# A change to a kernel

A Trainium2 kernel in raw Bass. Each change is traced through the code before it is run; then its result is given, and at the end why.

## The inputs

The reference program's inputs, by name, type and shape:

~~~text
x: float32 [8, 128, 512]
ctx_4096: float32 [8, 128, 512]
mask_BxSxS2_bk0: bool [8, 128, 128]
mask_BxSxS2_ff0: float32 [8, 128, 128]
L0_xattn_position_bias: float32 [32, 128, 128]
L0_xattn_ln_weight: float32 [512]
L0_xattn_w_q: float32 [4096, 512]
L0_xattn_w_k: float32 [4096, 512]
L0_xattn_w_v: float32 [4096, 512]
L0_xattn_w_out: float32 [512, 4096]
L0_ffn_W_org: float32 [512, 512]
L0_ffn_lora_down: float32 [8, 512, 64]
L0_ffn_lora_up: float32 [8, 64, 512]
L0_ffn_lora_keys: float32 [8, 128]
L0_ffn_Wq: float32 [128, 512]
L1_xattn_Wq: float32 [512, 512]
L1_xattn_Wk: float32 [512, 128]
L1_xattn_Wv: float32 [512, 128]
L1_xattn_Wo: float32 [512, 512]
L1_ffn_Wq: float32 [64, 512]
L1_ffn_Wr: float32 [48, 64]
L1_ffn_aux_keys: float32 [128, 64]
L1_ffn_aux_values: float32 [128, 512]
L1_ffn_Wvd: float32 [32, 512]
L1_ffn_Wvu: float32 [512, 32]
L1_ffn_Wu1: float32 [128, 512]
L1_ffn_bu1: float32 [128]
L1_ffn_Wu2: float32 [1, 128]
L1_ffn_bu2: float32 [1]
L1_ffn_gate_w1: float32 []
L1_ffn_gate_bias: float32 []
L1_ffn_log_rel: float32 [128]
L2_xattn_conv_w: float32 [1, 2, 7]
L2_xattn_bn_gamma: float32 [1]
L2_xattn_bn_beta: float32 [1]
L2_ffn_W_base: float32 [512, 512]
L2_ffn_b_base: float32 [512]
L2_ffn_W_router: float32 [8, 512]
L2_ffn_lora_A: float32 [8, 16, 512]
L2_ffn_lora_B: float32 [8, 512, 16]
L3_xattn_wq: float32 [512, 4096]
L3_xattn_wk: float32 [512, 1024]
L3_xattn_wv: float32 [512, 1024]
L3_xattn_wo: float32 [4096, 512]
L3_ffn_route_w: float32 [8, 512]
L3_ffn_A: float32 [8, 16, 512]
L3_ffn_Bw: float32 [8, 512, 16]
~~~

## The kernel

This version passes the check below. Parts that the changes do not touch are left out, as marked.

~~~python
import numpy as np
import concourse.bass as bass
from concourse import mybir
from contextlib import ExitStack
F32 = mybir.dt.float32
F32R = mybir.dt.float32r
U8 = mybir.dt.uint8
ALU = mybir.AluOpType
ACT = mybir.ActivationFunctionType
AX = mybir.AxisListType
P = 128
B = 8
D = 512
DC = D // P
T = B * P
BH = B // 2
HALF = BH * P
# ... lines 18 to 20 left out
def wait(eng, sem, value):
    if not (isinstance(value, int) and value <= 0):
        eng.wait_ge(sem, value)
def product(pe, out, lhs, rhs, start, stop):
    if len(lhs) == 1:
        return pe.matmul(out, lhs[0], rhs[0], start=start, stop=stop)
    pe.matmul(out, lhs[0], rhs[0], start=start, stop=False)
    pe.matmul(out, lhs[0], rhs[1], start=False, stop=False)
    return pe.matmul(out, lhs[1], rhs[0], start=False, stop=stop)
def as_f32(ap):
    return ap.bitcast(F32)
class Core:
    def __init__(self, nc, ctx):
        self.nc, self.ctx = nc, ctx
        self.held = []
        self.x = self.sb(ctx, "x", [P, B, D])
        self.ident = self.sb(ctx, "ident", [P, P])
        self.neg_half = self.sb(ctx, "neg_half", [P, B])
        self.stats = self.sb(ctx, "stats", [P, B, 6])
        self.mv = self.sb(ctx, "mv", [P, B, 2])
# ... lines 41 to 47 stand in the diff
        self.var_done = self.sem("var_done")
        self.rstd_done = self.sem("rstd_done")
# ... lines 50 to 55 left out
    def hold_first(self, ctx):
        self.cin = self.pair(ctx, "ctx", [P, DC, T])
    def hold_kv(self, ctx):
        self.l1_wkv = self.pair(ctx, "l1_wkv", [P, DC, 2 * P])
        self.l1_kv_split = self.sem("l1_kv_split")
    def hold_second(self, ctx):
        self.cin2 = self.pair(ctx, "ctx2", [P, DC, T])
        self.ctx2_split = self.sem("ctx2_split")
    def statistics(self, dve, b):
        dve.bn_stats(self.stats[:, b, :], self.x[:, b, :]).then_inc(self.stats_done, 1)
    def sb(self, ctx, name, shape, dt=F32):
        return ctx.enter_context(self.nc.sbuf_tensor(name, shape, dt))
    def pair(self, ctx, name, shape):
        return (self.sb(ctx, name + "_hi", shape, F32R), self.sb(ctx, name + "_lo", shape, F32R))
    def sem(self, name):
        handle = self.nc.alloc_semaphore(name=name)
        self.held.append(handle)
        return handle
# ... lines 74 to 78 left out
def norm_stage(core, xn, xt, loads, act_first=None, pool_then=None, act_then=None, dve_then=None):
    nc, n, n_split = core.nc, core.norms, core.split_norms
    core.norms += 1
    split = isinstance(xt, tuple)
    core.split_norms += split
    with nc.Block() as block:
# ... lines 85 to 88 left out
        def _(dve):
# ... lines 90 to 95 left out
            for b in range(B):
                dve.tensor_scalar(xn[:, b, :], core.x[:, b, :], core.mv[:, b, 0:1], core.rstd[:, b:b + 1],
# ... lines 98 to 151 left out
def l0_attention(core, dram):
    nc, x, bank = core.nc, core.x, core.bank
    with ExitStack() as ctx:
        sb = lambda name, shape, dt=F32: core.sb(ctx, "l0x_" + name, shape, dt)
        pair = lambda name, shape: core.pair(ctx, "l0x_" + name, shape)
        sem = lambda name: core.sem("l0x_" + name)
        qin = pair("qin", [P, DC, T])
        cin = core.cin
        w_qk = [pair("w_qk0", [P, 2, DC, P]), pair("w_qk1", [P, 2, DC, P])]
        w_v = pair("w_v", [P, DC, 2 * P])
        w_o = pair("w_o", [P, 2, D])
# ... lines 163 to 166 left out
        probs_t = sb("probs_t", [P, B, P])
# ... lines 168 to 170 left out
        top, row_sum, inv_sum = sb("top", [P, B]), sb("row_sum", [P, B]), sb("inv_sum", [P, B])
        idle = sb("idle", [P, 1])
        work, top8 = sb("work", [P, TPT, P]), sb("top8", [P, TPT, 8])
        var2, r2, shift = sb("var2", [P, B]), sb("r2", [P, B]), sb("shift", [P, B])
# ... lines 175 to 182 left out
        probs = [sb("probs0", [P, B, P]), sb("probs1", [P, B, P])]
# ... lines 184 to 199 left out
        exp_done, sum_ok, inv_done, probs_ready = sem("exp_done"), sem("sum_ok"), sem("inv_done"), sem("probs_ready")
        t_full, t_act, t_dve = sem("t_full"), sem("t_act"), sem("t_dve")
# ... lines 202 to 215 left out
        def turns(body, eng):
            body(0, True, False)
            with eng.Fori(1, N - 1) as t:
                body(t, False, False)
            body(N - 1, False, True)
        with nc.Block() as block:
            @block.sync
            def _(sp):
# ... lines 224 to 252 left out
                def turn(t, first, last):
# ... lines 254 to 277 left out
                def split_low(i, raw, w, hi, ready):
                    f = flat4 if len(raw.shape) == 4 else flat
                    pool.wait_ge(hi, i + 1)
                    pool.tensor_tensor(f(w[1]), f(raw), as_f32(f(w[0])), ALU.subtract).then_inc(ready, 1)
# ... lines 282 to 371 left out
                def scores(h, needed):
                    pe.wait_ge(ring_drained, needed)
                    wait(pe, scores_read, 2 * h)
                    for half in range(2):
                        for y in range(BH):
                            t = slice((half * BH + y) * P, (half * BH + y + 1) * P)
                            mm = product(pe, bank[4 + half][:, y * P:(y + 1) * P], [q[:, t]], [k[:, t]], True, True)
                        mm.then_inc(scores_full, 1)
                def transpose_probs(h, j):
                    pe.wait_ge(probs_ready, h + 1)
                    wait(pe, h_drained, 2 * h)
                    for half in range(2):
                        for y in range(BH):
                            mm = pe.transpose(bank[6 + half][:, y * P:(y + 1) * P], probs[j][:, half * BH + y, :],
                                              core.ident[:, :])
                        mm.then_inc(t_full, 1)
                def weigh_values(h, v, j):
                    for half in range(2):
                        pe.wait_ge((t_act, t_dve)[half], h + 1)
                        for y in range(BH):
                            b = half * BH + y
                            mm = product(pe, bank[6 + half][:, y * P:(y + 1) * P], [v[:, b, j * P:(j + 1) * P]],
                                         [probs_t[:, b, :]], True, True)
                        mm.then_inc(h_full, 1)
                def project_out(i, at):
                    pe.wait_ge(o_ready, i + 1)
                    pe.wait_ge(h_drained, 4 * i + 4)
                    for b in range(B):
                        wait(pe, ring_drained, at + b - 3)
                        for j in range(2):
                            mm = product(pe, bank[b % 4][:, :], [heads[s][:, j, b * P:(b + 1) * P] for s in range(2)],
                                         [w_o[s][:, j, :] for s in range(2)], j == 0, j == 1)
                        mm.then_inc(ring_full, 1)
# ... lines 405 to 479 left out
                def copy_probs(h):
                    act.wait_ge(t_full, 2 * h + 1)
                    act.activation(probs_t[:, 0:BH, :], bank[6][:, :].rearrange("p (b n) -> p b n", b=BH), ACT.Copy
                                   ).then_inc(t_act, 1)
# ... lines 484 to 543 left out
            def _(dve):
# ... lines 545 to 572 left out
                def copy_probs(h):
                    dve.wait_ge(t_full, 2 * h + 2)
                    dve.tensor_copy(probs_t[:, BH:B, :], bank[7][:, :].rearrange("p (b n) -> p b n", b=BH)
                                    ).then_inc(t_dve, 1)
# ... lines 577 to 582 left out
                def add_out(at, b):
                    dve.wait_ge(ring_full, at + b + 1)
                    dve.tensor_tensor(x[:, b, :], x[:, b, :], bank[b % 4][:, :], ALU.add).then_inc(ring_drained, 1)
# ... lines 586 to 684 left out
                def turn(t, first, last):
# ... lines 686 to 703 left out
def l0_ffn(core, dram):
    nc, x, bank = core.nc, core.x, core.bank
    E, R, EC = 8, 64, 4
    with ExitStack() as ctx:
        sb = lambda name, shape, dt=F32: core.sb(ctx, "l0f_" + name, shape, dt)
        sem = lambda name: core.sem("l0f_" + name)
        pair = lambda name, shape: core.pair(ctx, "l0f_" + name, shape)
        xn, xt = sb("xn", [P, B, D]), pair("xt", [P, DC, T])
        w_q, keys = pair("w_q", [P, DC, P]), sb("keys", [P, E])
# ... lines 713 to 717 left out
        top, total, inv = sb("top", [B, 1]), sb("total", [B, 1]), sb("inv", [B, 1])
# ... lines 719 to 752 left out
        scores_full, top_done, exp_done, inv_done = sem("scores_full"), sem("top_done"), sem("exp_done"), sem("inv_done")
# ... lines 754 to 756 left out
        scale = 1.0 / float(np.sqrt(P))
        with nc.Block() as block:
# ... lines 759 to 819 left out
            def _(act):
# ... lines 821 to 823 left out
                act.activation(query[:, :], query_parts[:, :], ACT.Copy, scale=1.0 / P).then_inc(query_done, 1)
                act.wait_ge(top_done, 1)
                act.activation(exps[:, :], bank[3][0:B, 0:E], ACT.Exp, bias=top[:, :], scale=scale,
                               accum_out=total[:, :]).then_inc(exp_done, 1)
# ... lines 828 to 830 left out
            def _(dve):
                for half in range(2):
                    dve.wait_ge(query_full, half + 1)
                    dve.tensor_reduce(query_parts[:, half * BH:(half + 1) * BH],
                                      bank[half][:, :].rearrange("p (b t) -> p b t", b=BH), AX.X, ALU.add
                                      ).then_inc(parts_done, 1)
                dve.wait_ge(scores_full, 1)
                dve.tensor_reduce(top[:, :], bank[3][0:B, 0:E], AX.X, ALU.max).then_inc(raw_done, 1)
                dve.wait_ge(raw_done, 1)
                dve.tensor_scalar(top[:, :], top[:, :], -scale, None, ALU.mult).then_inc(top_done, 1)
                dve.wait_ge(exp_done, 1)
                dve.reciprocal(inv[:, :], total[:, :]).then_inc(inv_done, 1)
                dve.wait_ge(inv_done, 1)
                dve.tensor_scalar(coef, exps[:, :].rearrange("b (e o) -> b e o", o=1).to_broadcast([B, E, R]),
                                  inv[:, 0:1], None, ALU.mult).then_inc(coef_done, 1)
# ... lines 846 to 849 left out
                for n in range(8):
                    j, half = n // 2, n % 2
                    dve.wait_ge(ring_full, n + 1)
                    dve.tensor_tensor(h[0][:, j, half * HALF:(half + 1) * HALF].rearrange("p (b t) -> p b t", b=BH),
                                      bank[4 + n % 4][:, :].rearrange("p (b t) -> p b t", b=BH),
                                      coef_t[:, j, half * BH:(half + 1) * BH].rearrange("p (b o) -> p b o", o=1)
                                      .to_broadcast([P, BH, P]), ALU.mult).then_inc(h_hi, 1)
                    dve.wait_ge(h_hi, n + 1)
                    for y in range(BH):
                        b = half * BH + y
                        last = dve.scalar_tensor_tensor(
                            h[1][:, j, b * P:(b + 1) * P], bank[4 + n % 4][:, y * P:(y + 1) * P], coef_t[:, j, b:b + 1],
                            as_f32(h[0][:, j, b * P:(b + 1) * P]), ALU.mult, ALU.subtract)
                    last.then_inc(ring_drained, 1)
                for b in range(B):
                    dve.wait_ge(ring_full, 8 + b + 1)
                    dve.tensor_tensor(x[:, b, :], x[:, b, :], bank[4 + b % 4][:, :], ALU.add).then_inc(ring_drained, 1)
                    dve.wait_ge(ring_drained, 8 + b + 1)
# ... lines 868 to 875 stand in the diff
    core.norms += 1
    with ExitStack() as ctx:
# ... lines 878 to 915 stand in the diff
                sp.dma_start(raw[:, :, :], dram["L1x_wq"]).then_inc(raw_loaded, 16)
                sp.wait_ge(w_ready, 1)
                sp.wait_ge(raw_loaded, 16)
# ... lines 919 to 925 stand in the diff
                                   pattern=[[-HD, KV]], channel_multiplier=1).then_inc(made, 1)
# ... lines 927 to 981 stand in the diff
                    mm.then_inc(core.xt_full, 1)
                pe.wait_ge(w_ready, 1)
                for half in range(2):
                    pe.wait_ge(core.xt_copied, B * n_norm + (half + 1) * BH)
                    for g in range(G):
                        for c in range(DC):
# ... lines 988 to 1061 stand in the diff
                act.activation(w_q[0][:, :, :], raw[:, :, :], ACT.Copy).then_inc(w_hi, 1)
# ... lines 1063 to 1068 stand in the diff
                                   bank[xt_bank(b)][:, :].rearrange("p (c t) -> p c t", c=DC), ACT.Copy).then_inc(xt_hi, 1)
                act.wait_ge(raw_loaded, 32)
                act.activation(w_o[0][:, :, :], raw[:, :, :], ACT.Copy).then_inc(w_hi, 1)
# ... lines 1072 to 1102 stand in the diff
                dve.wait_ge(core.mv_done, B * (n_norm + 1))
                dve.tensor_scalar_add(core.var_eps[:, :], core.mv[:, :, 1], EPS).then_inc(core.var_done, 1)
                for half in range(2):
                    dve.wait_ge(kt_hi, half + 1)
                    dve.tensor_tensor(kt[1][:, half_of(half)], bank[half][:, :], as_f32(kt[0][:, half_of(half)]),
                                      ALU.subtract).then_inc(kt_done, 1)
                dve.wait_ge(core.rstd_done, n_norm + 1)
# ... lines 1110 to 1120 stand in the diff
                                      bank[xt_bank(b)][:, :].rearrange("p (c t) -> p c t", c=DC),
                                      as_f32(xt[0][:, :, b * P:(b + 1) * P]), ALU.subtract).then_inc(core.xt_copied, 1)
# ... lines 1123 to 1187 stand in the diff
    TAU_LOW, TAU_HIGH, EARLY_EXIT = 0.5, 2.0, 0.05
    TAKEN = -3e38
    GELU = float(np.sqrt(2.0 / np.pi))
    with ExitStack() as ctx:
        sb = lambda name, shape, dt=F32: core.sb(ctx, "l1f_" + name, shape, dt)
        sem = lambda name: core.sem("l1f_" + name)
        xn, xt = sb("xn", [P, B, D]), sb("xt", [P, DC, T])
        w_q, w_r, keys = sb("w_q", [P, DC, BOT]), sb("w_r", [BOT, RD]), sb("keys", [BOT, SLOTS])
# ... lines 1196 to 1199 left out
        ones = sb("ones", [P, P])
# ... lines 1201 to 1204 left out
        top8, top, total = sb("top8", [P, B, TOPK]), sb("top", [P, B]), sb("total", [P, B])
# ... lines 1206 to 1208 left out
        names = (("L1f_wq", w_q), ("L1f_wr", w_r), ("L1f_keys", keys), ("L1f_values", values), ("L1f_wvd", w_vd),
                 ("L1f_wvu", w_vu), ("L1f_wu1", w_u1), ("L1f_wu2", w_u2), ("L1f_consts", consts), ("L1f_log_rel", log_rel))
        def loads(sp):
            for name, t in names:
                sp.dma_start(t[tuple(slice(None) for _ in t.shape)], dram[name]).then_inc(loaded, 16)
        norm_stage(core, xn, xt, loads)
        small_full, small_done, table_full, table_done = (sem("small_full"), sem("small_done"), sem("table_full"),
                                                          sem("table_done"))
        q_full, q_done, rq_full, rq_done = sem("q_full"), sem("q_done"), sem("rq_full"), sem("rq_done")
# ... lines 1218 to 1221 left out
        attn_step, top_done, exp_done = sem("attn_step"), sem("top_done"), sem("exp_done")
        t_full, t_done, aux_full, aux_read = sem("t_full"), sem("t_done"), sem("aux_full"), sem("aux_read")
# ... lines 1224 to 1227 left out
        with nc.Block() as block:
            @block.gpsimd
            def _(pool):
                pool.memset(ones[:, :], 1.0).then_inc(ones_done, 1)
                for b in range(B):
                    pool.tensor_tensor(x[:, b, :], x[:, b, :], xn[:, b, :], ALU.add).then_inc(y_added, 1)
# ... lines 1234 to 1398 left out
def l2_attention(core, dram):
    nc, x, bank = core.nc, core.x, core.bank
# ... lines 1401 to 1404 left out
    with ExitStack() as ctx:
        sb = lambda name, shape, dt=F32: core.sb(ctx, "l2x_" + name, shape, dt)
        sem = lambda name: core.sem("l2x_" + name)
        xn, xt = sb("xn", [P, B, D]), sb("xt", [P, DC, T])
# ... lines 1409 to 1416 left out
        small_loaded, made, const_done = sem("small_loaded"), sem("made"), sem("const_done")
# ... lines 1418 to 1574 left out
def routed_ffn(core, dram, name, top_k, softmax, base, scaling, out=None):
    nc, x, bank = core.nc, core.x, core.bank
    E, R = 8, 16
    with ExitStack() as ctx:
        sb = lambda n, shape, dt=F32: core.sb(ctx, name + "_" + n, shape, dt)
        sem = lambda n: core.sem(name + "_" + n)
        xn, xt = sb("xn", [P, B, D]), sb("xt", [P, DC, T])
        w_a, w_b = sb("w_a", [P, DC, P + E]), sb("w_b", [P, D])
        p, wide, wide2 = sb("p", [P, B, E]), sb("wide", [P, B, E, E]), sb("wide2", [P, B, E, E])
        before = sb("before", [P, 1, E, E])
        red, rank, weight = sb("red", [P, B]), sb("rank", [P, B, E]), sb("weight", [P, B, E])
        h, ht = sb("h", [P, B, E, R]), sb("ht", [P, T])
        loaded, base_loaded, made, before_done = sem("loaded"), sem("base_loaded"), sem("made"), sem("before_done")
# ... lines 1588 to 1600 left out
        a_full, a_read, step, exp_in, exp_out = sem("a_full"), sem("a_read"), sem("step"), sem("exp_in"), sem("exp_out")
        h_done, t_full, t_done, o_full, o_read, biased = (sem("h_done"), sem("t_full"), sem("t_done"), sem("o_full"),
                                                          sem("o_read"), sem("biased"))
# ... lines 1604 to 1730 left out
    nc, x, bank = core.nc, core.x, core.bank
    GROUPS, G = 8, 4
    HP = P // 2
    SCALE = 1.0 / float(np.sqrt(P))
    with ExitStack() as ctx:
        sb = lambda name, shape, dt=F32: core.sb(ctx, "l3x_" + name, shape, dt)
        pair = lambda name, shape: core.pair(ctx, "l3x_" + name, shape)
        sem = lambda name: core.sem("l3x_" + name)
        qin, cin = pair("qin", [P, DC, T]), core.cin2
        raw_kv, raw_q, raw_o = sb("raw_kv", [P, 2, DC, P]), sb("raw_q", [P, 2, DC, P]), sb("raw_o", [P, 2, D])
        w_kv = pair("w_kv", [P, 2, DC, P])
        w_q = [pair("w_q0", [P, 2, DC, P]), pair("w_q1", [P, 2, DC, P])]
        w_o = pair("w_o", [P, 2, D])
        kv_loaded, kv_hi, kv_ready = sem("kv_loaded"), sem("kv_hi"), sem("kv_ready")
        q_loaded, q_hi, q_ready = sem("q_loaded"), sem("q_hi"), sem("q_ready")
# ... lines 1746 to 1765 left out
        k, vt, v = sb("k", [P, T]), sb("vt", [P, T]), sb("v", [P, B, P])
# ... lines 1767 to 1769 left out
        probs = [sb("probs0", [P, B, P]), sb("probs1", [P, B, P])]
        probs_t = sb("probs_t", [P, B, P])
        heads = [pair("heads01", [P, 2, T]), pair("heads23", [P, 2, T])]
        mask = sb("mask", [P, B, P])
        top, row_sum, inv_sum = sb("top", [P, B]), sb("row_sum", [P, B]), sb("inv_sum", [P, B])
# ... lines 1775 to 1780 left out
        exp_done, inv_done, probs_ready = sem("exp_done"), sem("inv_done"), sem("probs_ready")
        t_full, t_act, t_dve = sem("t_full"), sem("t_act"), sem("t_dve")
        v_full, v_act, v_dve = sem("v_full"), sem("v_act"), sem("v_dve")
# ... lines 1784 to 1795 left out
        def turns(body, eng):
            body(0, True, False)
            with eng.Fori(1, N - 1) as g:
                body(g, False, False)
            body(N - 1, False, True)
# ... lines 1801 to 1813 left out
                def turn(g, first, last):
                    load_o(2 * g)
                    if not last:
                        sp.wait_ge(kv_ready, g + 1)
                        sp.dma_start(raw_kv[:, :, :, :], dram["L3_kv"][g + 1, :, :, :, :]).then_inc(kv_loaded, 16)
                        load_q(2 * g + 2, g + 1, 0)
                    load_o(2 * g + 1)
                    if not last:
                        load_q(2 * g + 3, g + 1, 1)
# ... lines 1823 to 1827 left out
                def split_low(n, raw, w, hi, ready):
                    f = flat4 if len(raw.shape) == 4 else flat
                    pool.wait_ge(hi, n + 1)
                    pool.tensor_tensor(f(w[1]), f(raw), as_f32(f(w[0])), ALU.subtract).then_inc(ready, 1)
# ... lines 1832 to 1889 left out
                def transpose_probs(h, j):
                    pe.wait_ge(probs_ready, h + 1)
                    wait(pe, h_drained, 2 * h)
                    for half in range(2):
                        for y in range(BH):
                            mm = pe.transpose(bank[6 + half][:, y * P:(y + 1) * P], probs[j % 2][:, half * BH + y, :],
                                              core.ident[:, :])
                        mm.then_inc(t_full, 1)
                def weigh_values(h):
                    for half in range(2):
                        pe.wait_ge((t_act, t_dve)[half], h + 1)
                        for y in range(BH):
                            b = half * BH + y
                            mm = product(pe, bank[6 + half][:, y * P:(y + 1) * P], [v[:, b, :]], [probs_t[:, b, :]],
                                         True, True)
                        mm.then_inc(h_full, 1)
# ... lines 1906 to 1969 left out
                def copy_probs(h):
                    act.wait_ge(t_full, 2 * h + 1)
                    act.activation(probs_t[:, 0:BH, :], bank[6][:, :].rearrange("p (b n) -> p b n", b=BH), ACT.Copy
                                   ).then_inc(t_act, 1)
# ... lines 1974 to 2043 left out
                def copy_probs(h):
                    dve.wait_ge(t_full, 2 * h + 2)
                    dve.tensor_copy(probs_t[:, BH:B, :], bank[7][:, :].rearrange("p (b n) -> p b n", b=BH)
                                    ).then_inc(t_dve, 1)
# ... lines 2048 to 2054 left out
                def add_out(at, batches, first_bank, final=False):
                    for n, b in enumerate(batches):
                        dve.wait_ge(ring_full, at + n + 1)
                        dve.tensor_tensor(x[:, b, :], x[:, b, :], bank[(first_bank + n) % 4][:, :], ALU.add
                                          ).then_inc(ring_drained, 1)
                        if final:
                            dve.wait_ge(ring_drained, at + n + 1)
                            core.statistics(dve, b)
# ... lines 2063 to 2104 left out
    ctx = ExitStack()
    with ctx:
        core = Core(nc, ctx)
# ... lines 2108 to 2181 left out
~~~

## The check

Each version is built for the chip and then run in the instruction-level simulator with its race detector on. The run must end, and the outputs must be finite and agree with the reference within bounds. A version can fail by a data race, a semaphore race, a deadlock, NaN or inf, wrong values, a read of memory that it has not written, or a refusal by the build. The simulator fills memory that was never written with NaN and refuses most reads of bytes that still belong to an earlier tile.

## Change 1, to the kernel above

~~~diff
--- before.py
+++ after.py
@@ -41,7 +41,8 @@
         self.var_eps = self.sb(ctx, "var_eps", [P, B])
         self.rstd = self.sb(ctx, "rstd", [P, B])
         self.crucial = self.sb(ctx, "crucial", [P, DC * B, P], U8)
-        self.bank = [ctx.enter_context(nc.psum_tensor(f"bank{n}", [P, 512], F32)) for n in range(8)]
+        self.psum = ctx.enter_context(nc.psum_tensor("bank", [P, 8, 512], F32))
+        self.bank = [self.psum[:, n, :] for n in range(8)]
         self.const_ready = self.sem("const_ready")
         self.stats_done = self.sem("stats_done")
         self.mv_done = self.sem("mv_done")
@@ -868,8 +869,11 @@
                     core.statistics(dve, b)
 L1_GROUPS, L1_QUERIES, L1_DIM = 8, 4, 16
 def l1_attention(core, dram):
-    nc, x, bank = core.nc, core.x, core.bank
+    nc, x, bank, psum = core.nc, core.x, core.bank, core.psum
     KV, G, HD = L1_GROUPS, L1_QUERIES, L1_DIM
+    ROWS, COLS = 64, 32
+    ROW_TILES, COL_TILES = P // ROWS, P // COLS
+    UNITS = B * G
     SCALE = 1.0 / float(np.sqrt(HD))
     w_kv = core.l1_wkv
     n_norm = core.norms
@@ -878,38 +882,36 @@
         sb = lambda name, shape, dt=F32: core.sb(ctx, "l1x_" + name, shape, dt)
         pair = lambda name, shape: core.pair(ctx, "l1x_" + name, shape)
         sem = lambda name: core.sem("l1x_" + name)
-        xn, xt = sb("xn", [P, B, D]), pair("xt", [P, DC, T])
+        xn = sb("xn", [P, B, D])
         w_q, w_o = pair("w_q", [P, DC, D]), pair("w_o", [P, G, D])
         raw = sb("raw", [P, DC, D])
         raw_loaded, w_hi, w_ready = sem("raw_loaded"), sem("w_hi"), sem("w_ready")
         q = core.cin
-        kt = pair("kt", [P, T])
-        v = sb("v", [P, B, KV, HD + 1])
-        same = sb("same", [P, KV])
-        kd = [pair(f"kd{j}", [P, KV, P]) for j in range(2)]
-        qb = [pair(f"qb{j}", [P, G, P]) for j in range(2)]
+        kd = pair("kd", [P, BH, T])
+        v = sb("v", [P, B, KV, COLS])
+        ones = sb("ones", [P, 2, COLS])
+        same, select = sb("same", [P, KV]), sb("select", [P, BH])
         top = [sb(f"top{n}", [P, KV]) for n in range(2)]
+        with ExitStack() as early:
+            xt, kt = core.pair(early, "l1x_xt", [P, DC, T]), core.pair(early, "l1x_kt", [P, T])
+            vt = core.sb(early, "l1x_vt", [P, T])
+        probs_t = [sb(f"probs_t{n}", [P, KV, G, P]) for n in range(2)]
         probs = [sb(f"probs{n}", [P, KV, P]) for n in range(2)]
-        probs_t = [sb(f"probs_t{n}", [P, KV, P]) for n in range(2)]
-        inv = sb("inv", [P, KV])
-        a, at = sb("a", [P, G, KV, HD]), pair("at", [P, G, P])
-        made, same_ready, ones_ready = sem("made"), sem("same_ready"), sem("ones_ready")
-        kt_full, kt_hi, kt_done, v_full, v_done = (sem("kt_full"), sem("kt_hi"), sem("kt_done"), sem("v_full"),
-                                                   sem("v_done"))
+        inv, a, at = sb("inv", [P, G, P]), sb("a", [P, G, P]), pair("at", [P, G, P])
+        made, same_ready, select_ready = sem("made"), sem("same_ready"), sem("select_ready")
+        filled, ones_ready = sem("filled"), sem("ones_ready")
+        kt_full, kt_hi, kt_done, kd_done = sem("kt_full"), sem("kt_hi"), sem("kt_done"), sem("kd_done")
+        vt_full, vt_done, v_full, v_done = sem("vt_full"), sem("vt_done"), sem("v_full"), sem("v_done")
         xt_hi, q_full, q_hi, q_done = sem("xt_hi"), sem("q_full"), sem("q_hi"), sem("q_done")
-        batch_ready = sem("batch_ready")
         s_full, top_done, shifted, exp_done = sem("s_full"), sem("top_done"), sem("shifted"), sem("exp_done")
-        t_full, t_done, a_full, inv_done, a_done = (sem("t_full"), sem("t_done"), sem("a_full"), sem("inv_done"),
-                                                    sem("a_done"))
-        at_full, at_hi, at_done, o_full, o_done = (sem("at_full"), sem("at_hi"), sem("at_done"), sem("o_full"),
-                                                   sem("o_done"))
+        t_full, t_done = sem("t_full"), sem("t_done")
+        sums_full, a_full, inv_done, a_done = sem("sums_full"), sem("a_full"), sem("inv_done"), sem("a_done")
+        at_hi, at_done, o_full, o_done = sem("at_hi"), sem("at_done"), sem("o_full"), sem("o_done")
         xt_bank = lambda b: (b + BH) % B
         q_bank = lambda half, g: bank[xt_bank(half * BH + g)]
         half_of = lambda half: slice(half * HALF, (half + 1) * HALF)
-        def turns(body, eng):
-            body(0, True)
-            with eng.Fori(1, B // 2) as t:
-                body(t, False)
+        def score_banks(u):
+            return psum[:, 2 * (u % 2):2 * (u % 2) + 2, :].rearrange("p r (m k) -> p (r m) k", m=BH)
         with nc.Block() as block:
             @block.sync
             def _(sp):
@@ -919,7 +921,6 @@
                 sp.dma_start(raw[:, :, :], dram["L1x_wo"]).then_inc(raw_loaded, 16)
             @block.gpsimd
             def _(pool):
-                pool.memset(v[:, :, :, :], 1.0).then_inc(ones_ready, 1)
                 pool.memset(same[:, :], 1.0).then_inc(made, 1)
                 pool.wait_ge(made, 1)
                 pool.affine_select(out=same[:, :], in_=same[:, :], compare_op=ALU.is_ge, fill=0.0, base=0,
@@ -927,55 +928,50 @@
                 pool.wait_ge(made, 2)
                 pool.affine_select(out=same[:, :], in_=same[:, :], compare_op=ALU.is_ge, fill=0.0, base=HD - 1,
                                    pattern=[[HD, KV]], channel_multiplier=-1).then_inc(same_ready, 1)
+                pool.wait_ge(same_ready, 1)
+                pool.tensor_tensor(select[:, :], same[:, 0:BH], same[:, BH:KV], ALU.add).then_inc(select_ready, 1)
                 pool.wait_ge(core.var_done, n_norm + 1)
                 pool.tensor_tensor(core.rstd[:, :], core.var_eps[:, :], core.neg_half[:, :], ALU.pow
                                    ).then_inc(core.rstd_done, 1)
-                for n, w in enumerate((w_q, w_o)):
+                def split_low(n, w):
                     pool.wait_ge(w_hi, n + 1)
                     pool.tensor_tensor(w[1][:, :, :], raw[:, :, :], as_f32(w[0][:, :, :]), ALU.subtract
                                        ).then_inc(w_ready, 1)
-                pool.wait_ge(same_ready, 1)
-                pool.wait_ge(kt_done, 2)
-                def prepare(b, j):
-                    wait(pool, s_full, G * (b - 1))
-                    tokens = bass.ds(b * P, P)
+                split_low(0, w_q)
+                pool.memset(v[:, :, :, :], 0.0).then_inc(filled, 1)
+                pool.memset(ones[:, :, :], 0.0).then_inc(filled, 1)
+                pool.wait_ge(select_ready, 1)
+                for half in range(2):
+                    pool.wait_ge(kt_done, half + 1)
                     for s in range(2):
-                        pool.tensor_tensor(kd[j][s][:, :, :],
-                                           as_f32(kt[s][:, tokens]).rearrange("p (o k) -> p o k", o=1)
-                                           .to_broadcast([P, KV, P]),
-                                           same[:, :].rearrange("p (n o) -> p n o", o=1).to_broadcast([P, KV, P]),
-                                           ALU.mult)
-                    if isinstance(b, int):
-                        pool.wait_ge(q_done, G if b == 0 else 2 * G)
-                    for s in range(2):
-                        last = pool.tensor_copy(qb[j][s][:, :, :], as_f32(q[s][:, :, tokens]))
-                    last.then_inc(batch_ready, 1)
-                def turn(t, first):
-                    prepare(2 * t, 0)
-                    prepare(2 * t + 1, 1)
-                turns(turn, pool)
+                        pool.tensor_tensor(kd[s][:, :, half_of(half)],
+                                           as_f32(kt[s][:, half_of(half)]).rearrange("p (o k) -> p o k", o=1)
+                                           .to_broadcast([P, BH, HALF]),
+                                           select[:, :].rearrange("p (s o) -> p s o", o=1).to_broadcast([P, BH, HALF]),
+                                           ALU.mult).then_inc(kd_done, 1)
+                pool.wait_ge(filled, 2)
+                for m in range(2):
+                    pool.memset(ones[:, m, m * HD:(m + 1) * HD], 1.0).then_inc(ones_ready, 1)
+                split_low(1, w_o)
+                for b in range(B):
+                    pool.wait_ge(at_hi, b + 1)
+                    pool.tensor_tensor(at[1][:, :, :], a[:, :, :], as_f32(at[0][:, :, :]), ALU.subtract
+                                       ).then_inc(at_done, 1)
             @block.tensor
             def _(pe):
                 pe.wait_ge(core.l1_kv_split, 1)
-                for half in range(2):
-                    for c in range(DC):
-                        mm = product(pe, bank[half][:, :], [w_kv[s][:, c, 0:P] for s in range(2)],
-                                     [core.cin[s][:, c, half_of(half)] for s in range(2)], c == 0, c == DC - 1)
-                    mm.then_inc(kt_full, 1)
-                for half in range(2):
-                    for y in range(BH):
-                        b = half * BH + y
+                for n, done in enumerate((kt_full, vt_full)):
+                    for half in range(2):
                         for c in range(DC):
-                            mm = product(pe, bank[2 + half][:, y * P:(y + 1) * P],
-                                         [core.cin[s][:, c, b * P:(b + 1) * P] for s in range(2)],
-                                         [w_kv[s][:, c, P:2 * P] for s in range(2)], c == 0, c == DC - 1)
-                    mm.then_inc(v_full, 1)
+                            mm = product(pe, bank[2 * n + half][:, :], [w_kv[s][:, c, n * P:(n + 1) * P] for s in range(2)],
+                                         [core.cin[s][:, c, half_of(half)] for s in range(2)], c == 0, c == DC - 1)
+                        mm.then_inc(done, 1)
                 for b in range(B):
                     pe.wait_ge(core.xn_done, B * n_norm + b + 1)
                     if b == BH:
                         pe.wait_ge(kt_done, 2)
                     if b == BH + 2:
-                        pe.wait_ge(v_done, 2)
+                        pe.wait_ge(vt_done, 2)
                     for c in range(DC):
                         mm = pe.transpose(bank[xt_bank(b)][:, c * P:(c + 1) * P], xn[:, b, c * P:(c + 1) * P],
                                           core.ident[:, :])
@@ -988,74 +984,71 @@
                             mm = product(pe, q_bank(half, g)[:, :], [w_q[s][:, c, g * P:(g + 1) * P] for s in range(2)],
                                          [xt[s][:, c, half_of(half)] for s in range(2)], c == 0, c == DC - 1)
                         mm.then_inc(q_full, 1)
-                def scores(b, j, g):
-                    wait(pe, shifted, G * b + g - 1)
-                    if g == 0:
-                        pe.wait_ge(batch_ready, b + 1)
-                    for n in range(2):
-                        mm = product(pe, bank[2 * (g % 2) + n][:, :], [qb[j][s][:, g, :] for s in range(2)],
-                                     [kd[j][s][:, n * BH:(n + 1) * BH, :].rearrange("p n k -> p (n k)") for s in range(2)],
-                                     True, True)
+                pe.wait_ge(q_done, G)
+                pe.wait_ge(vt_done, 2)
+                for half in range(2):
+                    for y in range(BH):
+                        b = half * BH + y
+                        mm = pe.transpose(bank[4 + half][:, y * P:(y + 1) * P], vt[:, b * P:(b + 1) * P], core.ident[:, :])
+                    mm.then_inc(v_full, 1)
+                def scores(u):
+                    b, g = u // G, u % G
+                    tokens = slice(b * P, (b + 1) * P)
+                    wait(pe, shifted, u - 1)
+                    for n, (ql, kl) in enumerate(((0, 0), (1, 0), (0, 1))):
+                        for r in range(ROW_TILES):
+                            rows = slice(r * ROWS, (r + 1) * ROWS)
+                            mm = pe.matmul(bank[2 * (u % 2) + r][:, :].rearrange("p (m k) -> p m k", m=BH),
+                                           q[ql][rows, g, tokens], kd[kl][rows, :, tokens], start=n == 0, stop=n == 2)
                     mm.then_inc(s_full, 1)
-                def transpose_probs(b, g):
-                    pe.wait_ge(exp_done, G * b + g + 1)
-                    wait(pe, t_done, 2 * (G * b + g))
+                def transpose_probs(u):
+                    pe.wait_ge(exp_done, u + 1)
+                    wait(pe, t_done, u)
                     for m in range(KV):
-                        mm = pe.transpose(bank[4 + m // BH][:, (m % BH) * P:(m % BH + 1) * P], probs[g % 2][:, m, :],
+                        mm = pe.transpose(bank[4 + m // BH][:, (m % BH) * P:(m % BH + 1) * P], probs[u % 2][:, m, :],
                                           core.ident[:, :])
-                        if m % BH == BH - 1:
-                            mm.then_inc(t_full, 1)
-                def weigh_values(b, g):
-                    wait(pe, a_done, G * b + g)
-                    for m in range(KV):
-                        if m % BH == 0:
-                            pe.wait_ge(t_done, 2 * (G * b + g) + m // BH + 1)
-                        mm = product(pe, bank[6][:, m * (HD + 1):(m + 1) * (HD + 1)], [probs_t[g % 2][:, m, :]],
-                                     [v[:, bass.ds(b, 1), m, :].rearrange("p o d -> p (o d)")], True, True)
-                    mm.then_inc(a_full, 1)
-                def transpose_result(b):
-                    pe.wait_ge(a_done, G * b + G)
+                    mm.then_inc(t_full, 1)
+                def weigh(b, bk, weights, full):
+                    pe.wait_ge(t_done, G * b + G)
+                    for m in range(2):
+                        for j in range(COL_TILES):
+                            n = 2 * j + m
+                            mm = pe.matmul(bank[bk][j * COLS:(j + 1) * COLS, :].rearrange("p (g t) -> p g t", g=G),
+                                           weights(n), probs_t[b % 2][:, n, :, :], start=m == 0, stop=m == 1)
+                    mm.then_inc(full, 1)
+                def add_up(b):
                     wait(pe, o_done, b)
-                    for g in range(G):
-                        mm = pe.transpose(bank[7][:, g * P:(g + 1) * P], a[:, g, :, :].rearrange("p n d -> p (n d)"),
-                                          core.ident[:, :])
-                    mm.then_inc(at_full, 1)
+                    weigh(b, 7, lambda n: ones[:, n % 2, :], sums_full)
+                def weigh_values(b):
+                    wait(pe, a_done, b)
+                    weigh(b, 6, lambda n: v[:, b, n, :], a_full)
                 def project_out(b):
+                    pe.wait_ge(inv_done, b + 1)
                     pe.wait_ge(at_done, b + 1)
                     for g in range(G):
                         mm = product(pe, bank[7][:, :], [at[s][:, g, :] for s in range(2)],
                                      [w_o[s][:, g, :] for s in range(2)], g == 0, g == G - 1)
                     mm.then_inc(o_full, 1)
-                def batch(b, j, first):
-                    scores(b, j, 0)
-                    if not first:
-                        weigh_values(b - 1, 2)
-                        transpose_probs(b - 1, 3)
-                    scores(b, j, 1)
-                    if not first:
-                        weigh_values(b - 1, 3)
-                    transpose_probs(b, 0)
-                    scores(b, j, 2)
-                    if not first:
-                        transpose_result(b - 1)
-                    weigh_values(b, 0)
-                    transpose_probs(b, 1)
-                    scores(b, j, 3)
-                    if not first:
-                        project_out(b - 1)
-                    weigh_values(b, 1)
-                    transpose_probs(b, 2)
-                def turn(t, first):
-                    batch(2 * t, 0, first)
-                    batch(2 * t + 1, 1, False)
                 pe.wait_ge(q_done, 2 * G)
+                pe.wait_ge(kd_done, 4)
+                scores(0)
+                scores(1)
+                pe.wait_ge(v_done, 4)
                 pe.wait_ge(w_ready, 2)
-                turns(turn, pe)
-                weigh_values(B - 1, 2)
-                transpose_probs(B - 1, 3)
-                weigh_values(B - 1, 3)
-                transpose_result(B - 1)
-                project_out(B - 1)
+                pe.wait_ge(ones_ready, 2)
+                for u in range(2, UNITS + 6):
+                    if u < UNITS:
+                        scores(u)
+                    if u - 2 < UNITS:
+                        transpose_probs(u - 2)
+                    b, phase = (u - 6) // G, (u - 6) % G
+                    if 0 <= b < B:
+                        if phase == 0:
+                            add_up(b)
+                        if phase == 1:
+                            weigh_values(b)
+                        if phase == 3:
+                            project_out(b)
             @block.scalar
             def _(act):
                 act.wait_ge(raw_loaded, 16)
@@ -1063,6 +1056,9 @@
                 for half in range(2):
                     act.wait_ge(kt_full, half + 1)
                     act.activation(kt[0][:, half_of(half)], bank[half][:, :], ACT.Copy).then_inc(kt_hi, 1)
+                for half in range(2):
+                    act.wait_ge(vt_full, half + 1)
+                    act.activation(vt[:, half_of(half)], bank[2 + half][:, :], ACT.Copy).then_inc(vt_done, 1)
                 for b in range(B):
                     act.wait_ge(core.xt_full, B * n_norm + b + 1)
                     act.activation(xt[0][:, :, b * P:(b + 1) * P],
@@ -1072,31 +1068,30 @@
                 for half in range(2):
                     for g in range(G):
                         act.wait_ge(q_full, half * G + g + 1)
-                        act.activation(q[0][:, g, half_of(half)], q_bank(half, g)[:, :], ACT.Copy).then_inc(q_hi, 1)
-                def batch(b, first):
-                    for g in range(G):
-                        act.wait_ge(shifted, G * b + g + 1)
-                        act.activation(probs[g % 2][:, :, :], probs[g % 2][:, :, :], ACT.Exp, scale=SCALE
-                                       ).then_inc(exp_done, 1)
-                        if g == 1 and not first:
-                            result_high(b - 1)
-                        for n in range(2):
-                            act.wait_ge(t_full, 2 * (G * b + g) + n + 1)
-                            act.activation(probs_t[g % 2][:, n * BH:(n + 1) * BH, :],
-                                           bank[4 + n][:, :].rearrange("p (m k) -> p m k", m=BH), ACT.Copy
-                                           ).then_inc(t_done, 1)
+                        act.activation(q[0][:, g, half_of(half)], q_bank(half, g)[:, :], ACT.Copy, scale=SCALE
+                                       ).then_inc(q_hi, 1)
+                def copy_probs(u):
+                    b, g = u // G, u % G
+                    act.wait_ge(t_full, u + 1)
+                    wait(act, sums_full, b - 1)
+                    wait(act, a_full, b - 1)
+                    act.activation(probs_t[b % 2][:, :, g, :], psum[:, 4:6, :].rearrange("p h (m k) -> p (h m) k", m=BH),
+                                   ACT.Copy).then_inc(t_done, 1)
                 def result_high(b):
-                    act.wait_ge(at_full, b + 1)
-                    act.activation(at[0][:, :, :], bank[7][:, :].rearrange("p (g t) -> p g t", g=G), ACT.Copy
-                                   ).then_inc(at_hi, 1)
-                def turn(t, first):
-                    batch(2 * t, first)
-                    batch(2 * t + 1, False)
-                turns(turn, act)
-                result_high(B - 1)
+                    act.wait_ge(a_done, b + 1)
+                    wait(act, o_full, b)
+                    act.activation(at[0][:, :, :], a[:, :, :], ACT.Copy).then_inc(at_hi, 1)
+                for u in range(UNITS + 4):
+                    if u < UNITS:
+                        act.wait_ge(shifted, u + 1)
+                        wait(act, t_full, u - 1)
+                        act.activation(probs[u % 2][:, :, :], probs[u % 2][:, :, :], ACT.Exp).then_inc(exp_done, 1)
+                    if 1 <= u <= UNITS:
+                        copy_probs(u - 1)
+                    if u >= 7 and (u - 7) % G == 0:
+                        result_high((u - 7) // G)
             @block.vector
             def _(dve):
-                wide = lambda t: t[:, :].rearrange("p (n o) -> p n o", o=1)
                 dve.wait_ge(core.stats_done, B * (n_norm + 1))
                 for b in range(B):
                     dve.bn_aggr(core.mv[:, b, :], core.stats[:, b, :]).then_inc(core.mv_done, 1)
@@ -1110,11 +1105,6 @@
                 for b in range(B):
                     dve.tensor_scalar(xn[:, b, :], core.x[:, b, :], core.mv[:, b, 0:1], core.rstd[:, b:b + 1],
                                       ALU.subtract, ALU.mult).then_inc(core.xn_done, 1)
-                dve.wait_ge(ones_ready, 1)
-                for half in range(2):
-                    dve.wait_ge(v_full, half + 1)
-                    dve.tensor_copy(v[:, half * BH:(half + 1) * BH, :, 0:HD],
-                                    bank[2 + half][:, :].rearrange("p (b n d) -> p b n d", b=BH, n=KV)).then_inc(v_done, 1)
                 for b in range(B):
                     dve.wait_ge(xt_hi, b + 1)
                     dve.tensor_tensor(xt[1][:, :, b * P:(b + 1) * P],
@@ -1123,65 +1113,55 @@
                 for half in range(2):
                     for g in range(G):
                         dve.wait_ge(q_hi, half * G + g + 1)
-                        dve.tensor_tensor(q[1][:, g, half_of(half)], q_bank(half, g)[:, :],
-                                          as_f32(q[0][:, g, half_of(half)]), ALU.subtract).then_inc(q_done, 1)
-                def shift(b, g):
-                    s = bank[2 * (g % 2):2 * (g % 2) + 2]
-                    dve.wait_ge(s_full, G * b + g + 1)
-                    wait(dve, shifted, G * b + g - 1)
-                    for n in range(2):
-                        dve.tensor_reduce(top[g % 2][:, n * BH:(n + 1) * BH], s[n][:, :].rearrange("p (m k) -> p m k", m=BH),
-                                          AX.X, ALU.max).then_inc(top_done, 1)
-                    wait(dve, t_full, 2 * (G * b + g - 1))
-                    for n in range(2):
-                        dve.wait_ge(top_done, 2 * (G * b + g) + n + 1)
-                        last = dve.tensor_tensor(
-                            probs[g % 2][:, n * BH:(n + 1) * BH, :], s[n][:, :].rearrange("p (m k) -> p m k", m=BH),
-                            wide(top[g % 2])[:, n * BH:(n + 1) * BH, :].to_broadcast([P, BH, P]), ALU.subtract)
-                    last.then_inc(shifted, 1)
-                def divide(b, g):
-                    bk = bank[6][:, 0:KV * (HD + 1)].rearrange("p (n d) -> p n d", d=HD + 1)
-                    dve.wait_ge(a_full, G * b + g + 1)
-                    dve.reciprocal(inv[:, :], bk[:, :, HD]).then_inc(inv_done, 1)
-                    dve.wait_ge(inv_done, G * b + g + 1)
-                    dve.tensor_tensor(a[:, g, :, :], bk[:, :, 0:HD], wide(inv).to_broadcast([P, KV, HD]), ALU.mult
+                        dve.scalar_tensor_tensor(q[1][:, g, half_of(half)], q_bank(half, g)[:, :], SCALE,
+                                                 as_f32(q[0][:, g, half_of(half)]), ALU.mult, ALU.subtract
+                                                 ).then_inc(q_done, 1)
+                def padded_values(half):
+                    dve.wait_ge(v_full, half + 1)
+                    for m in range(2):
+                        dve.tensor_copy(
+                            v[:, half * BH:(half + 1) * BH, :, :].rearrange("p b (r m) d -> p b r m d", m=2)
+                            [:, :, :, m, m * HD:(m + 1) * HD],
+                            bank[4 + half][:, :].rearrange("p (b r m d) -> p b r m d", b=BH, r=KV // 2, m=2)[:, :, :, m, :]
+                        ).then_inc(v_done, 1)
+                def shift(u):
+                    wait(dve, exp_done, u - 1)
+                    dve.wait_ge(s_full, u + 1)
+                    dve.tensor_reduce(top[u % 2][:, :], score_banks(u), AX.X, ALU.max).then_inc(top_done, 1)
+                    wait(dve, t_full, u - 1)
+                    dve.wait_ge(top_done, u + 1)
+                    dve.tensor_tensor(probs[u % 2][:, :, :], score_banks(u),
+                                      top[u % 2][:, :].rearrange("p (n o) -> p n o", o=1).to_broadcast([P, KV, P]),
+                                      ALU.subtract).then_inc(shifted, 1)
+                def invert(b):
+                    dve.wait_ge(sums_full, b + 1)
+                    wait(dve, a_done, b)
+                    dve.reciprocal(inv[:, :, :], bank[7][:, :].rearrange("p (g t) -> p g t", g=G)).then_inc(inv_done, 1)
+                def divide(b):
+                    dve.wait_ge(a_full, b + 1)
+                    dve.wait_ge(inv_done, b + 1)
+                    wait(dve, at_done, b)
+                    dve.tensor_tensor(a[:, :, :], bank[6][:, :].rearrange("p (g t) -> p g t", g=G), inv[:, :, :], ALU.mult
                                       ).then_inc(a_done, 1)
-                def result_low(b):
-                    dve.wait_ge(at_hi, b + 1)
-                    dve.tensor_tensor(at[1][:, :, :], bank[7][:, :].rearrange("p (g t) -> p g t", g=G),
-                                      as_f32(at[0][:, :, :]), ALU.subtract).then_inc(at_done, 1)
                 def add_out(b):
                     dve.wait_ge(o_full, b + 1)
-                    xb = x[:, bass.ds(b, 1), :].rearrange("p o d -> p (o d)")
-                    dve.tensor_tensor(xb, xb, bank[7][:, :], ALU.add).then_inc(o_done, 1)
-                def batch(b, first):
-                    shift(b, 0)
-                    if not first:
-                        divide(b - 1, 2)
-                    shift(b, 1)
-                    if not first:
-                        divide(b - 1, 3)
-                    shift(b, 2)
-                    if not first:
-                        result_low(b - 1)
-                    divide(b, 0)
-                    shift(b, 3)
-                    divide(b, 1)
-                    if not first:
-                        add_out(b - 1)
-                def turn(t, first):
-                    batch(2 * t, first)
-                    batch(2 * t + 1, False)
-                turns(turn, dve)
-                dve.wait_ge(o_done, B - 1)
-                for b in range(B - 1):
+                    dve.tensor_tensor(x[:, b, :], x[:, b, :], bank[7][:, :], ALU.add).then_inc(o_done, 1)
+                    dve.wait_ge(o_done, b + 1)
                     core.statistics(dve, b)
-                divide(B - 1, 2)
-                divide(B - 1, 3)
-                result_low(B - 1)
-                add_out(B - 1)
-                dve.wait_ge(o_done, B)
-                core.statistics(dve, B - 1)
+                dve.wait_ge(filled, 2)
+                padded_values(0)
+                padded_values(1)
+                for u in range(UNITS + 6):
+                    if u < UNITS:
+                        shift(u)
+                    b, phase = (u - 6) // G, (u - 6) % G
+                    if 0 <= b < B:
+                        if phase == 0:
+                            invert(b)
+                        if phase == 1:
+                            divide(b)
+                        if phase == 3:
+                            add_out(b)
 def l1_ffn(core, dram):
     nc, x, bank = core.nc, core.x, core.bank
     BOT, RD, SLOTS, TOPK, VB = 64, 48, P, 8, 32
~~~

### Trace

1. The diff, in its order.
 - Core: eight PSUM tensors become one `psum` [P, 8, 512], and `bank[n]` is a view of it.
 - Setup: ROWS=64, COLS=32, UNITS=32. `kd` is [P,4,1024], `v` is [P,8,8,32]. `ones`, `select` and `vt` are new. `xt`, `kt`, `vt` sit in a closed inner stack, and `probs_t`, `probs`, `inv`, `a` are allocated after it.
 - Pool: `select`, zero fills, `kd`, and `at[1]`.
 - PE: V is computed transposed in banks 2 and 3, then transposed into 4 and 5. Scores use two row tiles in banks 0/1 or 2/3. Weighing uses four column tiles in banks 6 and 7.
 - ACT: `vt` copy, scaled q, one copy of `probs_t` per unit, `at[0]`.
 - DVE: scaled q low part, padded `v`, one shift per unit, `invert`, `divide`, `add_out`. `Fori` loops become Python loops.

2. PSUM views. Each bank is 512 fp32 = 2 KiB and eight make 16 KiB, so view n is bank n. In `score_banks`, r steps 512 and m steps 128 with count 4; (r m) merges to step 128, count 8. `psum[:, 4:6, :]` merges alike. Uses of `bank` in omitted lines cannot be checked.

3. Space, bytes per partition. Old: xn 16384, xt 32768, w_q+w_o 32768, raw 8192, kt 8192, v 4352, same 32, kd 16384, qb 8192, top 64, probs 8192, probs_t 8192, inv 32, a 2048, at 4096 = 149888. New: before the inner stack 16384+32768+8192+32768+8192+256+32+16+64 = 98672. Inner: 32768+8192+4096 = 45056. After: 32768+8192+2048+2048+4096 = 49152, total 147824. It shrinks.

4. Overlay. With stack allocation `probs_t0/1` lie on xt hi/lo, `probs0/1` on kt hi/lo, and `inv` and `a` on vt; `at` lies past them. Can `shift(0)` overwrite kt while Pool reads it? It waits `s_full` 1, and PE issued `scores(0)` after `pe.wait_ge(kd_done, 4)`. Closed. `copy_probs(0)` waits `t_full` 1, which follows all q products and, by `q_done` 8, DVE's xt reads. `invert(0)` waits `sums_full` 1, behind the vt transposes on PE. The handles are used after their stack closes; every new tensor is written before its first read.

5. Pool constants. `same[p,n]` is 1 for p//16 == n, so `select[p,s]` is 1 for p//16 in {s, s+4}. Waits `made`, `same_ready`, `select_ready` separate the steps. `filled` reaches 2 before ones are written to `ones[:, m, 16m:16m+16]`, two disjoint pieces. PE waits `ones_ready` 2. The removed `wait_ge(ones_ready, 1)` on DVE is replaced by `dve.wait_ge(filled, 2)` before `padded_values`.

6. Prologue banks. kt in 0,1; vt in 2,3. xt for b=4,5 uses 0,1 behind `kt_done` 2; b=6,7 uses 2,3 behind `vt_done` 2. q half 0 uses 4..7, half 1 uses 0..3. V transposes go to 4,5: is half-0 q still being read there? `pe.wait_ge(q_done, G)` covers units 0..3, each after ACT's `q_hi`. `scores(0)` and `(1)` wait `q_done` 8. `transpose_probs(0)` in 4,5 follows `v_done` 4. q overwrites cin only after `q_full`, behind the kt and vt products.

7. Prologue deadlock. Pool publishes rstd before its kd waits. `kt_done` needs PE kt products and ACT, neither needing Pool. `split_low(1)` waits `w_hi` 2, which ACT gives after the xt copies and `raw_loaded` 32; that needs `w_ready` 1, given early. DVE reaches padding after q_done 8, and PE issues the V transposes without needing more than q_done 4 and vt_done 2. No cycle.

8. V layout. Source (b r m d) = 4·4·2·16 = 512. Destination head 2r+m takes columns 16m..16m+15; both sides [P,4,4,16]. Four increments match `v_done` 4.

9. Scores. Row tile r with slot s selects head 4r+s, and `score_banks` index is 4r+s. Terms are (hi,hi), (lo,hi), (hi,lo), as in `product`. The tiles write different banks, so the row-tile conflict the Trainium skill's PSUM page describes does not arise. The one increment is on the last matmul; the TensorE page says matmuls complete in program order. SCALE = 0.25 is applied to both q parts, and Exp drops it.

10. Weighing. n = 2j+m writes partitions 32j..32j+31; head n lands at 32j+16m+d = 16n+d, the row order of `w_o`. `start` at m=0 clears quadrant j only, then m=1 adds the other half onto it. Do four starts in one bank clear each other? The zero region in the PSUM page is bank × written quadrants, and each j has its own. Stationary is 32 columns, moving 4·128=512, both F32. `ones` gives each head's sum on all its 16 partitions, so `inv` has no zero denominator.

11. Unit pipeline. `scores(2)` waits `shifted` 1. `shift(u)` waits `exp_done` u-1, which also proves the earlier read of `top[u%2]` ended, and `t_full` u-1 frees `probs[u%2]`. `transpose_probs(u)` waits `t_done` u, freeing banks 4,5. `copy_probs(8)` (b=2, slot 0) waits `sums_full` 1 and `a_full` 1, ending batch 0's reads.

12. Batch stages. u=6: `add_up(0)` waits `t_done` 4. u=7: `weigh_values(0)`; DVE runs `shift(7)` then `divide(0)`. ACT at u=7 reaches `result_high(0)` after exp(7) and copy(6); copy(6) needs PE u=8, which needs exp(6) and `t_done` 6 only. u=9: `project_out(0)` waits `inv_done` 1, so bank 7's sums are read, and `at_done` 1. u=10: `add_up(1)` waits `o_done` 1; DVE gives it after `shift(9)`, whose scores and transpose 7 were issued at PE u=9. No cycle.

13. Reuse: bank 6 by `a_done` b; `inv` by `a_done` b; `a` by `at_done` b, after ACT's and Pool's reads; `at[0]` by `o_full` b, which follows Pool's `at_done` b; `at[1]` by `at_hi` b+1, which follows `o_full` b.

14. Tail. PE's u=33 transposes unit 31, and ACT copied it at u=32 once ready. u=34, 35, 37 serve batch 7; the loop ends at 37. ACT's `result_high(7)` is u=35, within 36. Every batch gets one `statistics` after `o_done` b+1, eight in all.

15. Operands. Pool touches SBUF only; narrow PSUM writes are absent; kd and q low are written as F32R. Row start 64 and column starts 32j are legal positions. Semaphores grow by four; the total in use is not printed.

16. Weighing. No fault was found. The riskiest new access is the overlay of `probs` on kt, closed by `pe.wait_ge(kd_done, 4)` ahead of `scores(0)`; next is the shared bank 7, closed by `inv_done` and `o_done`. Residual risk is builder handling of tiled fp32 matmuls and of closed-stack handles. A pass is forecast.

Verdict before the run: it passes the check (chance of passing: 77 in 100).

### Result

The version passed the check. It also gave the right result on a Trainium2 chip.

## Why change 1 passed

A near version deadlocked:

~~~text
DeadlockException: Deadlock detected!
simulate(): machine quiescent with 5 timeline(s) still parked — deadlock:
  The program has branches, so an instruction said to be still to come may never run.
  Core 0: ACT is stuck at I-6164 (EventSemaphore, just before kernel.py:1083): l1x_a_done (Sem225) is 8 and must be >= 9. Everything found on this core that adds to it has run; DVE I-6500 (TensorTensor, kernel.py:1144) is the last in program order.
[cut]
~~~

From that version to this one:

~~~diff
--- before.py
+++ after.py
@@ -1037,5 +1037,5 @@
                 pe.wait_ge(w_ready, 2)
                 pe.wait_ge(ones_ready, 2)
-                for u in range(2, UNITS + 8):
+                for u in range(2, UNITS + 6):
                     if u < UNITS:
                         scores(u)
@@ -1082,5 +1082,5 @@
                     wait(act, o_full, b)
                     act.activation(at[0][:, :, :], a[:, :, :], ACT.Copy).then_inc(at_hi, 1)
-                for u in range(UNITS + 7):
+                for u in range(UNITS + 4):
                     if u < UNITS:
                         act.wait_ge(shifted, u + 1)
@@ -1089,6 +1089,6 @@
                     if 1 <= u <= UNITS:
                         copy_probs(u - 1)
-                    if u >= 6 and (u - 6) % G == 0:
-                        result_high((u - 6) // G)
+                    if u >= 7 and (u - 7) % G == 0:
+                        result_high((u - 7) // G)
             @block.vector
             def _(dve):
@@ -1152,8 +1152,8 @@
                 padded_values(0)
                 padded_values(1)
-                for u in range(UNITS + 8):
+                for u in range(UNITS + 6):
                     if u < UNITS:
                         shift(u)
-                    b, phase = (u - 5) // G, (u - 5) % G
+                    b, phase = (u - 6) // G, (u - 6) % G
                     if 0 <= b < B:
                         if phase == 0:
~~~

The easiest place to break is the tail, where each engine unrolls its own lagged schedule. PE and DVE guard the batch index with `if 0 <= b < B:`, but ACT's `result_high` has no upper guard. Only the loop bound and the lag limit it.

In this version `for u in range(UNITS + 4):` ends at u=35, and `if u >= 7 and (u - 7) % G == 0:` fires at 7, 11, ..., 35. That is b=0 to 7, eight calls. The last call waits `a_done` 8, and DVE's `divide` gives exactly eight increments.

The near version ran `range(UNITS + 7)`, so u reached 38, with `(u - 6) // G`. It fired at 6, 10, ..., 38, and u=38 gives b=8. `result_high(8)` then waits `act.wait_ge(a_done, b + 1)`, which is 9. The message says the same: ACT is stuck, `l1x_a_done` "is 8 and must be >= 9", and everything found that adds to it has run.

By count, either ACT edit alone would stop at b=7: lag 6 up to u=35 ends at u=34, and lag 7 up to u=38 ends at u=35. Neither mix was run.

The rule comes from the code and the message: a wait may not exceed the total of all increments.

The trace in hindsight. The forecast was right. Step 14 decided it: "`result_high(7)` is u=35, within 36", with DVE and PE also ending at batch 7. It placed the last call but did not remark that ACT has no guard on b.

Step 12 is false where it says PE u=8 "needs exp(6) and `t_done` 6 only": `scores(8)` stands first and waits `shifted` 7. DVE's `shift(6)` gives that, so no cycle follows.

The result settles step 16's doubts on tiled fp32 matmuls and closed-stack handles, and step 15's unprinted semaphore total. Step 2 left the omitted uses of `bank` open; the check found no fault there. The correct result on the chip is a separate fact.

To carry over. When a runtime loop is unrolled into lagged stages per engine, compute each stage's last index from its loop bound and lag, and compare its final wait with the total increments, above all where no `0 <= b < B` guard stands.
